# A change to a kernel

A Trainium2 kernel in raw Bass. Each change is traced through the code before it is run; then its result is given, and at the end why.

## The inputs

From the reference program:

~~~python
kernel_name = 'mk_xattn_ffn_d2_seqx_r4_a936d3'
~~~

The reference program's inputs, by name, type and shape:

~~~text
x: float32 [8, 256, 512]
ctx_2048: float32 [8, 256, 512]
mask_Bx1x2048_fk1: float32 [8, 1, 512]
mask_BxSx4224_bf0: bool [8, 256, 1056]
L0_xattn_Wq: float32 [256, 256]
L0_xattn_bq: float32 [256]
L0_xattn_Wk: float32 [256, 256]
L0_xattn_bk: float32 [256]
L0_xattn_Wv: float32 [256, 256]
L0_xattn_bv: float32 [256]
L0_ffn_weight1: bfloat16 [1408, 512]
L0_ffn_weight2: bfloat16 [1408, 512]
L0_ffn_weight3: bfloat16 [512, 1408]
L1_xattn_wq: float32 [512, 512]
L1_xattn_wk: float32 [512, 512]
L1_xattn_wv: float32 [512, 512]
L1_xattn_wo: float32 [512, 512]
L1_ffn_w1: float32 [1408, 512]
L1_ffn_w2: float32 [1408, 512]
L1_ffn_w3: float32 [512, 1408]
~~~

## The kernel

This version passes the check below. Parts that the changes do not touch are left out, as marked.

~~~python
from contextlib import ExitStack
import concourse.bass as bass
from concourse import mybir
F32 = mybir.dt.float32
BF16 = mybir.dt.bfloat16
FP16 = mybir.dt.float16
ALU = mybir.AluOpType
ACT = mybir.ActivationFunctionType
AX = mybir.AxisListType
P = 128
B = 8
S = 256
D = 512
F = 1408
DK = D // P
SK = S // P
# ... lines 17 to 41 left out
def wait(eng, sem, value):
    if isinstance(value, int) and value <= 0:
        return
    eng.wait_ge(sem, value)
# ... lines 46 to 52 left out
    def __init__(self, eng, sem, base=0):
        self.eng, self.sem, self.base, self.n = eng, sem, base, 0
# ... lines 55 to 58 left out
def make_tools(nc, ctx):
    def sb(name, shape, dt):
        return ctx.enter_context(nc.sbuf_tensor(name, shape, dt))
    def ps(name, shape, dt=F32):
        return ctx.enter_context(nc.psum_tensor(name, shape, dt))
    def sem(name):
        return ctx.enter_context(nc.semaphore(name))
    return sb, ps, sem
def weights_block(nc, keep, dram, A):
    early = ExitStack()
    sb, ps, sem = make_tools(nc, early)
# ... lines 70 to 75 left out
    keep["x_in"] = [sem(f"x_in2_{h}") for h in range(2)]
    keep["out_store"] = sem("out_store")
    scope = ExitStack()
    sb, ps, sem = make_tools(nc, scope)
    WIDE = BPP * QB
# ... lines 81 to 110 left out
    wq = keep["x_early"][:].bitcast(BF16)[:, 0:WIDE]
# ... lines 112 to 123 left out
    w_in = [sem(f"w_in{w}") for w in range(3)]
# ... lines 125 to 188 left out
    def sync(sp):
# ... lines 190 to 211 left out
        load(0, 3, FK, w_in[0])
        yield "first weight"
        load(1, 0, FK, w_in[1])
        peaks_round(0)
        load(2, 0, DK, w_in[2])
# ... lines 217 to 232 left out
    def scalar(act):
# ... lines 234 to 241 left out
        for u in range(UNITS):
            w, q = u // 4, u % 4
            act.wait_ge(clipped, u + 1)
            for j in range(NA):
# ... lines 246 to 248 left out
                nc.scalar.activation(sa[:, n % RING_A, :], wn[w][:, UNIT * q:UNIT * (q + 1)], ACT.Sign,
                                     bias=edge[:, j:j + 1]).then_inc(a_made, 1)
# ... lines 251 to 258 left out
    def tensor(pe):
        pe.wait_ge(const_b, 3)
        done = 0
        def side_job(n):
# ... lines 263 to 274 left out
            for e in range(m):
                last = nc.tensor.transpose(pt[:, P * e:P * (e + 1)], wq[:, c0 + P * e:c0 + P * (e + 1)],
# ... lines 277 to 304 left out
    def vector(dve):
        step = Chain(dve, chain)
# ... lines 307 to 311 left out
        def peaks(n):
            w, lo, hi = PEAKS[n]
            dve.wait_ge(w_in[w] if n else w_first, 16)
# ... lines 315 to 318 left out
        def prepare(u):
            w, q = u // 4, u % 4
            part = wn[w][:, UNIT * q:UNIT * (q + 1)]
            by = rpeak[:, w, UB * q:UB * (q + 1)].unsqueeze(2).broadcast_to([P, UB, QB])
# ... lines 323 to 338 left out
        def scalers(r):
# ... lines 340 to 344 left out
            mean_b = mean[:, v0:v1].unsqueeze(2).broadcast_to([SP_P, n, P])
            step(nc.vector.tensor_tensor(cen[:, v0:v1, :], pk[:, v0:v1, :], mean_b, ALU.subtract))
# ... lines 347 to 353 left out
            step(nc.vector.tensor_tensor(dq6, cen6, qf[:, two].unsqueeze(2).broadcast_to([SP_P, 2 * n, QB]), ALU.mult))
            step(nc.vector.tensor_scalar(qs[:, v0:v1, :], dq[:, v0:v1, :], ROUND, ROUND, ALU.add, ALU.subtract))
# ... lines 356 to 358 left out
            step(nc.vector.tensor_tensor(dq6, qs6, rq[:, two].unsqueeze(2).broadcast_to([SP_P, 2 * n, QB]), ALU.mult))
            nc.vector.tensor_tensor(rp[:, v0:v1, :], dq[:, v0:v1, :], mean_b, ALU.add).then_inc(rep_done, 1)
        def dequantise(u):
# ... lines 362 to 368 left out
            out = wq[:, UNIT * q:UNIT * (q + 1)]
            nc.vector.scalar_tensor_tensor(out[:, 0:512].rearrange("p (n e) -> p n e", e=QB),
                                           a[:, 0, :].rearrange("p (n e) -> p n e", e=QB), OFFSET,
                                           by[:, 0:8].unsqueeze(2).broadcast_to([P, 8, QB]), ALU.add, ALU.mult)
            nc.vector.scalar_tensor_tensor(out[:, 512:1408].rearrange("p (a n e) -> p a n e", a=2, e=QB),
                                           a[:, 1:3, 0:448].rearrange("p a (n e) -> p a n e", e=QB), OFFSET,
                                           by[:, 8:22].rearrange("p (a n) -> p a n", a=2).unsqueeze(3)
                                           .broadcast_to([P, 2, 7, QB]), ALU.add, ALU.mult).then_inc(unit_dve, 1)
# ... lines 377 to 404 left out
def attention_scales_of(keep):
    t = keep["att_scales"]
    return t[:, 0:6], t[:, 6:12], t[:, 12:14], t[:, 14:15], t[:, 15:16]
def early_tiles(keep):
    x = keep["x_early"][:, 0:2 * SK * D].rearrange("p (h k d) -> p h k d", h=2, d=D)
    xn = keep["x_early"][:, 2 * SK * D:3 * SK * D].rearrange("p (k d) -> p k d", d=D)
    return x, xn
def head_attention_block(nc, keep, dram, A):
    W = keep["weights"]
    with ExitStack() as ctx:
        ctx.enter_context(W["scope"])
        sb, ps, sem = make_tools(nc, ctx)
        wq = sb("wq", [P, SK, S], F32)
        wk = sb("wk", [P, SK, S], F32)
        wv = sb("wv", [P, SK, S], F32)
        bq = sb("bq", [P, SK], F32)
        bq4 = sb("bq4", [P, SK], F32)
        bk = sb("bk", [P, SK], F32)
        bv = sb("bv", [P, S], F32)
        halfpow = sb("halfpow", [P, SK], F32)
        pjunk = sb("pjunk", [P, 64], F32)
# ... lines 426 to 432 stand in the diff
        mv = sb("mv", [P, SK, 2], F32)
        rstd = sb("rstd", [P, SK], F32)
        mrow = sb("mrow", [P, D], F32)
        mall = sb("mall", [B, D], F32)
        mcol = sb("mcol", [P, DK, B], F32)
        msrc = sb("msrc", [P, DK], F32)
        splits = sb("splits", [P, 6 * D], F32)
        qf = [splits[:, D * i:D * (i + 1)] for i in range(2)]
        qp = [splits[:, D * (2 + i):D * (3 + i)].bitcast(FP16).rearrange("p (r t) -> p r t", r=2) for i in range(2)]
        qb = [splits[:, D * (2 + i):D * (3 + i)].bitcast(BF16).rearrange("p (r t) -> p r t", r=2) for i in range(2)]
        stacks = sb("stacks", [P, 2, NG * D], F32)
        Qs, Ks = (stacks[:, i].bitcast(FP16).rearrange("p (g s t) -> p g s t", g=NG, s=2) for i in range(2))
        Qb, Kb = (stacks[:, i].bitcast(BF16).rearrange("p (g s t) -> p g s t", g=NG, s=2) for i in range(2))
        mrows = sb("mask_rows", [B, 8, D], FP16)
        bks = sb("bks", [P, SK], F32)
        htops = sb("head_tops", [P, 8], F32)
        htop5 = sb("head_top5", [5, 8], F32)
        hbound = sb("head_bound", [P, 8], F32)
        hscale = sb("head_scale", [P, 8], F32)
        prob = W["prob"]
        vst = sb("vst", [P, DK, S], F32)
# ... lines 454 to 460 left out
        x2, xn2 = early_tiles(keep)
        xh, xl = keep["x_parts"][:, 0], keep["x_parts"][:, 1]
        hid_scale, ctx_top = keep["hid_scale"], keep["ctx_top"]
        rep_rows = tgt[0:SP_P, 0, 0:P].bitcast(BF16).rearrange("p (w j) -> p w j", w=2)
        one_row = tgt[0:1, 0, P:2 * P]
        ones5 = tgt[0:5, 0, 2 * P:3 * P]
        rep_top = tgt[0:SP_P, 1, 0:2]
        rep_two = tgt[0:1, 1, 2:4]
        hid_one = tgt[0:1, 1, 4:5]
        tops = tgt[:, 1, 8:13]
        top5 = tgt[0:5, 1, 16:17]
        diag5 = tgt[0:5, 1, 24:29]
        bound = tgt[:, 1, 32:37]
        inv = tgt[:, 1, 40:46]
        scale, unscale, kv_scale, s_scale, o_scale = attention_scales_of(keep)
        raw = [inputs[:].rearrange("p a k d -> p (a k d)"), splits[:, 0:4 * D]]
        turned2 = W["level"][0][:, 0:2, :]
        level = [W["level"][i][:, c, :] for i in range(2) for c in range(3)]
        pA, pB = level[0:3], level[3:6]
        pV, pM = W["pV"], W["pM"]
        mk, mr = xres[0:B, 0, :], xres[0:B, 1, :]
# ... lines 482 to 493 stand in the diff
        filled = [sem(f"filled{i}") for i in range(NG)]
        maxrow = [sem(f"maxrow{i}") for i in range(NG)]
        x_t = A["x"].rearrange("b (k p) d -> b p k d", p=P)
        c_t = A["ctx"].rearrange("b (k p) d -> b p k d", p=P)
        x1_t = dram["x1"].rearrange("b (k p) d -> b p k d", p=P)
        m_row = A["mask"]
        FILL = 16 * 8
        LNCH = 3
        MISC = {
            (0, 0): [("q", 0, 1), ("k", 0, 1)], (0, 1): [("nm", 1, 0), None], (0, 2): [("t", 3, -1), None],
            (0, 3): [("o", 0, -1), ("o", 1, -1)],
            (1, 0): [("q", 1, 1), ("k", 1, 1)], (1, 1): [("nm", 2, 0), None], (1, 2): [("t", 0, 0), None],
            (2, 1): [("nm", 3, 0), None], (2, 2): [("t", 1, 0), None], (2, 3): [("v", 0, 1), ("v", 1, 1)],
            (3, 1): [("nm", 0, 1), None], (3, 2): [("t", 2, 0), None],
        }
        LAST = {(2, 1): [None, ("rep", 0, 0)], (2, 3): [None, ("one", 0, 0)], (3, 0): [("x", 0, 0), None],
                (3, 1): [("top", 0, 0), None], (3, 3): [("spread", 0, 0), None]}
        FIRST = {3: ("mask", 0, 0), 4: ("htop", 0, 0), 5: ("hspread", 0, 0), 6: ("q", 0, 0), 7: ("k", 0, 0), 8: ("q", 1, 0),
                 9: ("k", 1, 0), 10: ("v", 0, 0), 11: ("v", 1, 0)}
        def emptied(kind, i, n):
            if kind == "mask":
# ... lines 515 to 523 left out
            if kind == "t":
                return s["t_done"], 4 * n + i + 1
            if kind == "nm":
                return s["nm_act"], 4 * n + i + 1
# ... lines 528 to 535 left out
            return s["out_done"], 2 * n + i + 2
# ... lines 537 to 548 left out
            if at:
                return here[at - 1], b
            return (PROLOGUE[-1], b) if first else (steady[-1], b - 1)
        block = ctx.enter_context(nc.Block())
        def over_sequences(body):
            for b in range(B):
                body(b, b == 0, b == B - 1, b >= B - 2)
        @block.sync
        def _(sp):
            weights = W["sync"](sp)
            next(weights)
            sp.dma_start(mk, A["mask"].rearrange("b o t -> (b o) t")).then_inc(s["mask_in"], 16)
            sp.dma_start(mall[:], A["mask"].rearrange("b o t -> (b o) t")).then_inc(s["mall_in"], 16)
            next(weights)
            sp.dma_start(xin[:], x_t[0]).then_inc(s["x_in"], 16)
            for t, src in ((wq, "a0wqt"), (wk, "a0wkt"), (wv, "a0wvt")):
                sp.dma_start(t[:], A[src].rearrange("(k p) o -> p k o", p=P)).then_inc(s["w_in"], 16)
            for t, src in ((bq, "a0bq"), (bk, "a0bk")):
                sp.dma_start(t[:], A[src].rearrange("(k p) -> p k", p=P),
                             allow_slow_non_contiguous=True).then_inc(s["w_in"], 16)
            sp.dma_start(bv[:], A["a0bv"].partition_broadcast(P)).then_inc(s["w_in"], 16)
            def load_x(b):
# ... lines 571 to 578 stand in the diff
            def store_parts(b, ot):
                for n, to in enumerate((dram["q"], dram["k"])):
                    sp.wait_ge(s["q_pool"], 4 * b + 2 * ot + n + 1)
                    to = to[b, :, P * ot:P * (ot + 1), :].rearrange("r p t -> p r t")
                    high = to[:, 0:3:2, :] if n else to[:, 0:2, :]
                    sp.dma_start(high, qb[n][:, 0:1, :].broadcast_to([P, 2, D])).then_inc(q_out[n], 16)
                    sp.dma_start(to[:, 2 - n, :], qb[n][:, 1, :]).then_inc(q_out[n], 16)
            def fill(b, g):
                wait(sp, s["b_pe"], 64 * b + 16 * (g + 1) - 64)
                stored = 32 * (2 * b + g // 2 + 1)
                sp.wait_ge(q_out[0], stored)
                sp.wait_ge(q_out[1], stored)
                of = slice(4 * HD * g, 4 * HD * (g + 1))
                for h in range(2):
                    at = HALF * h
                    for to, src in ((Qb, dram["q"]), (Kb, dram["k"])):
                        parts = src[b, :, of, :].rearrange("r (d s h) t -> h r d s t", s=2, h=2)[h]
                        sp.dma_start(to[at:at + MASK_ROW, g, :, :], parts).then_inc(filled[g], 16)
                    rq, rk = dram["rowq"][b], dram["rowk"][b, 0:STACK - MASK_ROW]
                    sp.dma_start(Qb[at + MASK_ROW:at + MAX_ROW, g, :, :],
                                 rq.unsqueeze(1).broadcast_to([MASK_ROWS, 2, D])).then_inc(filled[g], 16)
                    sp.dma_start(Kb[at + MASK_ROW:at + STACK, g, :, :],
                                 rk.unsqueeze(1).broadcast_to([STACK - MASK_ROW, 2, D])).then_inc(filled[g], 16)
            def store_masks():
                rows = mrows[:].bitcast(BF16)
                for to, src, times in ((dram["rowq"][:, 0:3], rows[:, 0:1], 3), (dram["rowq"][:, 3:6], rows[:, 1:2], 3),
# ... lines 605 to 608 left out
                    if times > 1:
                        src = src.broadcast_to([B, times, D])
                    sp.dma_start(to, src).then_inc(s["mask_out"], 16)
            def load_attention_weights():
                sp.wait_ge(s["v_pe"], 2 * B)
                sp.wait_ge(q_out[0], 64 * B)
                sp.wait_ge(q_out[1], 64 * B)
                for i, n in enumerate(WAT):
                    wait(sp, s["topped"], i - 1)
# ... lines 618 to 620 left out
            load_ctx(0)
            next(weights)
            for lo, hi, home in ((0, 4, flat_stacks), (4, 7, splits[:]), (7, 8, homes[7])):
                sp.dma_start(home.rearrange("p (b k d) -> p b k d", k=SK, d=D),
                             A["ctx"][lo:hi].rearrange("b (k p) d -> p b k d", p=P)).then_inc(s["ctx_in"], 16)
            next(weights)
            load_x(1)
            sp.wait_ge(s["mask_done"], 1)
            store_masks()
            sp.wait_ge(s["mask_out"], 16 * 9)
            for ot in range(2):
                store_parts(0, ot)
                fill(0, 2 * ot)
                fill(0, 2 * ot + 1)
            load_ctx(1)
            load_mrow(1)
            def body(b, first, last, ending):
                if b == 4:
                    sp.wait_ge(s["out_store"], 16 * 3)
                    sp.wait_ge(W["turned_act"], W["turns"])
                    for h in range(2):
                        sp.dma_start(x2[:, h], x1_t[h]).then_inc(keep["x_in"][h], 16)
                if last:
# ... lines 644 to 649 stand in the diff
                    fill(b + 1, 0)
                if not first:
                    sp.wait_ge(s["out_done"], 2 * b + 1)
                    sp.dma_start(x1_t[b - 1], xres[:]).then_inc(s["out_store"], 16)
                if not last:
                    store_parts(b + 1, 1)
                    fill(b + 1, 1)
                if not last:
                    fill(b + 1, 2)
                sp.wait_ge(s["out_store"], 16 * (b + 1))
                sp.dma_start(xres[:], x_t[b]).then_inc(s["xr_in"], 16)
                if last:
# ... lines 662 to 668 stand in the diff
            sp.wait_ge(s["out_done"], 2 * B + 1)
            sp.dma_start(x1_t[B - 1], xres[:]).then_inc(s["out_store"], 16)
        @block.tensor
        def _(pe):
            held = []
            def run(kind, i, n):
                if kind == "x":
                    pe.wait_ge(s["max_done"], 64 * B)
                    pe.wait_ge(s["ln_done"], 2 * B + 2)
                    for k in range(DK):
                        for t in range(SK):
                            c = (k % 2) * S + t * P
                            x = nc.tensor.transpose(turned2[:, k // 2, c:c + P], xn2[:, t, P * k:P * (k + 1)], keep["identf"][:])
                    x.then_inc(s["x_turned"], 1)
                    return
                if held:
                    pe.wait_ge(*emptied(*held.pop()))
                held.append((kind, i, n))
                if kind == "mask":
                    pe.wait_ge(s["mall_in"], 16)
                    for tt in range(DK):
                        x = nc.tensor.transpose(pM[:, B * tt:B * (tt + 1)], mall[:, P * tt:P * (tt + 1)],
                                                keep["identf"][0:B, 0:B])
                    x.then_inc(s["mcol_pe"], 1)
                elif kind == "htop":
                    pe.wait_ge(s["htopped"], 5)
                    nc.tensor.matmul(pM[0:5, 0:P], htops[:, 0:5], keep["identf"][:], start=True,
                                     stop=True).then_inc(s["htop_pe"], 1)
                elif kind == "hspread":
                    pe.wait_ge(s["htop_diag"], 1)
                    nc.tensor.matmul(pM[:, 0:5], W["ones"][0:5, :], htop5[:, 1:6], start=True,
                                     stop=True).then_inc(s["hspread"], 1)
                elif kind in "qk":
# ... lines 702 to 709 stand in the diff
                    x.then_inc(s["q_pe"], 1)
                elif kind == "v":
# ... lines 712 to 718 stand in the diff
                    pe.wait_ge(s["av_act"], 4 * n + i + 1)
                    for tt in range(DK):
                        x = nc.tensor.transpose(pM[:, P * tt:P * (tt + 1)], U[:, P * tt:P * (tt + 1)],
                                                keep["identf"][:])
                    x.then_inc(s["t_pe"], 1)
                elif kind == "nm":
                    pe.wait_ge(s["nmp_done"], 4 * n + i + 1)
                    for tt in range(DK):
                        x = nc.tensor.matmul(pM[0:2 * G, P * tt:P * (tt + 1)], nmp[:, :, :, :, tt], keep["identb"][:],
                                             start=True, stop=True)
                    x.then_inc(s["nm_pe"], 1)
                elif kind == "rep":
                    pe.wait_ge(s["rep_peaked"], 1)
                    for w in range(2):
                        x = nc.tensor.matmul(pM[0:1, P * w:P * w + SP_P], rep_top[:, w:w + 1],
                                             keep["identf"][0:SP_P, 0:SP_P], start=True, stop=True)
                    x.then_inc(s["rep_turned"], 1)
                elif kind == "one":
                    pe.wait_ge(s["rep_peaked_one"], 1)
                    pe.wait_ge(s["scale_one"], 1)
                    nc.tensor.matmul(pM[:, 0:1], one_row, hid_one, start=True, stop=True).then_inc(s["scale_all"], 1)
# ... lines 740 to 746 left out
                else:
                    pe.wait_ge(s["t_done"], 4 * n + 4)
# ... lines 749 to 751 left out
                    x.then_inc(s["o_pe"], 1)
            def row_scores(b, g, u):
# ... lines 754 to 756 left out
                wait(pe, s["max_done"], n - 2)
# ... lines 758 to 761 left out
            def column_scores(b, g, c, j):
# ... lines 763 to 765 left out
                wait(pe, s["exp_done"], n - 2)
                rows = slice(HALF * (j % 2), HALF * (j % 2) + STACK)
                nc.tensor.matmul(pB[n % 3], Ks[rows, g, j // 2, P * c:P * (c + 1)], Qs[rows, g, j // 2, :],
                                 start=True, stop=True).then_inc(s["b_pe"], 1)
            def values(b, g, c):
                pe.wait_ge(s["exp_done"], 64 * b + 16 * g + 4 * c + 4)
                if c == 0:
                    wait(pe, s["av_act"], 4 * b + g)
# ... lines 774 to 777 left out
                x.then_inc(s["av_pe"], 1)
            for u in W["tensor"](pe):
                if u == 6:
                    pe.wait_ge(s["w_in"], 96)
# ... lines 782 to 819 left out
        def _(act):
            def q_evac(b, i, which=(0, 1)):
                for n in which:
                    act.wait_ge(s["q_pe"], 4 * b + 2 * i + n + 1)
                    if n == 0:
                        act.wait_ge(s["hscaled"], 1)
                    wait(act, s["q_pool"], 4 * b + 2 * i + n - 1)
                    nc.scalar.activation(qf[n][:], pM[:], ACT.Identity, bias=(bks if n else bq4)[:, i:i + 1],
                                         scale=hscale[:, 2 - n:3 - n]).then_inc(s["q_act"], 1)
            def nm_evac(b, g):
                act.wait_ge(s["nm_pe"], 4 * b + g + 1)
                if g >= 2:
                    act.wait_ge(maxrow[g - 2], 32 * (b + 1))
                else:
                    wait(act, maxrow[g + 2], 32 * b)
                nc.scalar.activation(nrow[g % 2][:], pM[0:2 * G, :], ACT.Copy).then_inc(s["nm_act"], 1)
            def exps(b, g, c, half):
                for j in (2 * half, 2 * half + 1):
                    act.wait_ge(s["b_pe"], 64 * b + 16 * g + 4 * c + j + 1)
                    if j == 0:
                        wait(act, s["av_pe"], 16 * b + 4 * (g - 1) + c + 1)
                    nc.scalar.activation(prob[:, c, j, :], pB[(64 * b + 16 * g + 4 * c + j) % 3], ACT.Exp,
                                         scale=hscale[:, 5:6]).then_inc(s["exp_done"], 1)
            def av_evac(b, g):
                act.wait_ge(s["av_pe"], 16 * b + 4 * g + 4)
                wait(act, s["t_pe"], 4 * b + g)
                nc.scalar.activation(U[:], pV[:], ACT.Copy).then_inc(s["av_act"], 1)
# ... lines 847 to 884 left out
        def _(pool):
            W["gpsimd"](pool)
            carry = Carrier(nc.gpsimd, pjunk)
            nc.gpsimd.memset(halfpow[:], -0.5)
            nc.gpsimd.memset(pjunk[:], 0.0).then_inc(s["const_ln"], 1)
            nc.gpsimd.memset(vt[:], 0.0).then_inc(s["vt_zero"], 1)
            pool.wait_ge(s["vt_zero"], 1)
            nc.gpsimd.memset(vt[:, :, :, :, HD:HD + 1], 1.0).then_inc(s["vt_zero"], 1)
            pool.wait_ge(s["vt_zero"], 2)
            pool.wait_ge(s["const_ln"], 1)
            def ln_pow(b):
                pool.wait_ge(s["ln_var"], b + 1)
                wait(pool, s["ln_done"], 2 * b)
                nc.gpsimd.tensor_tensor(rstd[:], mv[:, :, 1], halfpow[:], ALU.pow).then_inc(s["ln_rstd"], 1)
            def split(b, i, which=(0, 1)):
                for n in which:
# ... lines 901 to 904 left out
                    wait(pool, q_out[n], 32 * (2 * b + i))
                    wait(pool, s["q_pool"], e)
# ... lines 907 to 909 left out
                    nc.gpsimd.tensor_scalar(qp[n][:, 0, :], qf[n], 1.0, 0.0, ALU.mult, ALU.add).then_inc(s["plch"], 1)
                    pool.wait_ge(s["plch"], e + 1)
                    nc.gpsimd.tensor_tensor(qp[n][:, 1, :], qf[n], qp[n][:, 0, :], ALU.subtract).then_inc(s["q_pool"], 1)
            def value_group(b, g):
                if g == 0:
                    pool.wait_ge(s["mcol_set"], 1)
                    wait(pool, s["vt_ready"], 4 * b)
                    nc.gpsimd.tensor_copy(msrc[:], mcol[:, :, b]).then_inc(s["msrc_set"], 1)
                    pool.wait_ge(s["msrc_set"], b + 1)
                    pool.wait_ge(s["v_dve"], 2 * b + 2)
                wait(pool, s["av_pe"], 16 * b + 4 * (g - 1))
                carry()
                for c in range(DK):
                    x = nc.gpsimd.tensor_scalar(vt[:, g % 2, c, :, 0:HD],
                                                vst[:, c, 4 * HD * g:4 * HD * (g + 1)].rearrange("p (j d) -> p j d", d=HD),
                                                msrc[:, c:c + 1], 1.0, ALU.mult, ALU.mult)
                    x.then_inc(s["vt_ready"] if c == DK - 1 else s["vcopy"], 1)
            def max_rows(b, g):
                pool.wait_ge(s["nm_act"], 4 * b + g + 1)
                wait(pool, s["b_pe"], 64 * b + 16 * g - 48)
                for h in range(2):
                    pool.dma_start(Qb[HALF * h + MAX_ROW:HALF * h + STACK, g, :, :],
                                   nrow[g % 2][G * h:G * (h + 1), :].bitcast(BF16)).then_inc(maxrow[g], 16)
            mask_step = Chain(pool, s["mask_chain"])
            def copy(a, src):
                return nc.gpsimd.tensor_scalar(a, src, 1.0, 0.0, ALU.mult, ALU.add)
            def mask_parts(src, n):
# ... lines 937 to 954 stand in the diff
            value_group(0, 0)
            max_rows(0, 0)
            def body(b, first, last, ending):
                for g in range(NG):
                    if not last and g < 2:
                        split(b + 1, g, (0,))
                    if g < NG - 1:
                        max_rows(b, g + 1)
                    elif not last:
                        max_rows(b + 1, 0)
                    if g < NG - 1:
                        value_group(b, g + 1)
                    elif not last:
                        value_group(b + 1, 0)
                    if not last and g < 2:
                        split(b + 1, g, (1,))
                    if g == 2 and not ending:
                        ln_pow(b + 2)
                    if g >= 2 and last:
                        ln_pow(B + g - 2)
            over_sequences(body)
        @block.vector
        def _(dve):
            def ln_stats(b):
                dve.wait_ge(s["x_in"], 16 * (b + 1))
                for k in range(SK):
                    nc.vector.bn_stats(st[:, k, :], xin[:, k, :]).then_inc(s["ln_stat"], 1)
                for k in range(SK):
                    dve.wait_ge(s["ln_stat"], 4 * b + k + 1)
                    carry()
                    nc.vector.bn_aggr(mv[:, k, :], st[:, k, :]).then_inc(s["ln_stat"], 1)
                dve.wait_ge(s["ln_stat"], 4 * b + 4)
                nc.vector.tensor_scalar(mv[:, :, 1], mv[:, :, 1], LN_EPS, None, ALU.add).then_inc(s["ln_var"], 1)
            def dense_norm(h):
                b = B + h
                dve.wait_ge(keep["x_in"][h], 16)
                for k in range(SK):
                    nc.vector.bn_stats(st[:, k, :], x2[:, h, k, :]).then_inc(s["ln_stat"], 1)
                for k in range(SK):
                    dve.wait_ge(s["ln_stat"], 4 * b + k + 1)
                    carry()
                    nc.vector.bn_aggr(mv[:, k, :], st[:, k, :]).then_inc(s["ln_stat"], 1)
                dve.wait_ge(s["ln_stat"], 4 * b + 4)
                nc.vector.tensor_scalar(mv[:, :, 1], mv[:, :, 1], LN_EPS, None, ALU.add).then_inc(s["ln_var"], 1)
                dve.wait_ge(s["ln_rstd"], b + 1)
                if h:
                    dve.wait_ge(s["x_turned"], 1)
                for k in range(SK):
                    nc.vector.tensor_scalar(xn2[:, k, :], x2[:, h, k, :], mv[:, k, 0:1], rstd[:, k:k + 1],
                                            ALU.subtract, ALU.mult).then_inc(s["ln_done"], 1)
            def dense_low():
                dve.wait_ge(s["x_high"], 1)
                nc.vector.scalar_tensor_tensor(xl.rearrange("p k t -> p (k t)"), turned2.rearrange("p a b -> p (a b)"), XS,
                                               xh.rearrange("p k t -> p (k t)"), ALU.mult,
                                               ALU.subtract).then_inc(s["x_low"], 1)
# ... lines 1010 to 1021 left out
            def attention_scales():
# ... lines 1023 to 1027 left out
                step(nc.vector.scalar_tensor_tensor(inv[:, 4:6], bound[:, 0:2], float(D),
                                                    bound[:, 4:5].broadcast_to([P, 2]), ALU.mult, ALU.max))
# ... lines 1030 to 1065 left out
            def ln_apply(b):
                dve.wait_ge(s["ln_rstd"], b + 1)
                wait(dve, s["q_pe"], 4 * b - 1)
                for k in range(SK):
                    nc.vector.tensor_scalar(tgt[:, k, :], xin[:, k, :], mv[:, k, 0:1], rstd[:, k:k + 1],
                                            ALU.subtract, ALU.mult).then_inc(s["ln_done"], 1)
            def head_tops():
                dve.wait_ge(s["w_in"], 96)
                for n, t in enumerate((wq[:].rearrange("p k o -> p (k o)"), wk[:].rearrange("p k o -> p (k o)"), bq[:], bk[:])):
# ... lines 1075 to 1077 left out
                dve.wait_ge(s["ctx_summed"], B)
                nc.vector.tensor_reduce(htops[:, 4:5], ctx_top[:], AX.X, ALU.max).then_inc(s["htopped"], 1)
            def head_top():
                dve.wait_ge(s["htop_pe"], 1)
                nc.vector.tensor_reduce(htop5[:, 0:1], pM[0:5, 0:P], AX.X, ALU.max).then_inc(s["htop_read"], 1)
                dve.wait_ge(s["htop_read"], 1)
                nc.vector.tensor_scalar(htop5[:, 1:6], keep["identf"][0:5, 0:5], htop5[:, 0:1], None,
                                        ALU.mult).then_inc(s["htop_diag"], 1)
            def head_scales():
                step = Chain(dve, s["hs_chain"])
                dve.wait_ge(s["hspread"], 1)
                nc.vector.tensor_scalar(hbound[:, 0:5], pM[:, 0:5], 1.0e-15, None, ALU.max).then_inc(s["hbound_read"], 1)
                dve.wait_ge(s["hbound_read"], 1)
                step(nc.vector.scalar_tensor_tensor(hbound[:, 5:6], hbound[:, 0:1], 8192.0, hbound[:, 2:3], ALU.mult, ALU.add))
                step(nc.vector.scalar_tensor_tensor(hbound[:, 6:7], hbound[:, 4:5], 1.0 * P, hbound[:, 1:2], ALU.mult, ALU.mult))
                step(nc.vector.tensor_tensor(hbound[:, 6:7], hbound[:, 6:7], hbound[:, 3:4], ALU.add))
                step(nc.vector.reciprocal(hbound[:, 5:7], hbound[:, 5:7]))
                bits = hbound[:, 5:7].bitcast(mybir.dt.int32)
                step(nc.vector.tensor_scalar(bits, bits, 0x7F800000, None, ALU.bitwise_and))
                step(nc.vector.tensor_scalar(hscale[:, 0:2], hbound[:, 5:7], 2.0 ** 13, MASK_BY, ALU.mult, ALU.min))
                step(nc.vector.tensor_scalar(hscale[:, 2:3], hscale[:, 0:1], 0.25, None, ALU.mult))
                step(nc.vector.scalar_tensor_tensor(hscale[:, 3:4], hscale[:, 0:1], MASK_BY, hscale[:, 1:2], ALU.mult, ALU.mult))
# ... lines 1100 to 1107 stand in the diff
                    if u == 0:
                        wait(dve, s["nmp_done"], 4 * b + g - 1)
                    h, half, tt = row_unit(u)
                    nc.vector.tensor_reduce(nmx[:, g % 2, h, half, tt:tt + 1], pA[(64 * b + 16 * g + u) % 3], AX.X, ALU.max,
                                            negate=True).then_inc(s["max_done"], 1)
            def max_parts(b, g):
                e = 4 * b + g
                src = nmx[:, g % 2]
                dve.wait_ge(s["max_done"], 16 * (e + 1))
                wait(dve, s["nm_pe"], e)
                nc.vector.tensor_scalar(nmp[:, :, 0], src, 1.0 / MAX_BY, None, ALU.mult).then_inc(s["nm_a"], 1)
                dve.wait_ge(s["nm_a"], e + 1)
                nc.vector.scalar_tensor_tensor(nmp[:, :, 1], src, 1.0 / MAX_BY, nmp[:, :, 0], ALU.mult,
                                               ALU.subtract).then_inc(s["nmp_done"], 1)
            def v_evac(b, i):
                dve.wait_ge(s["v_pe"], 2 * b + i + 1)
                if i == 0:
                    wait(dve, s["vt_ready"], 4 * b)
                for k in range(2):
                    x = nc.vector.tensor_tensor(vst[:, 2 * i + k, :], pM[:, S * k:S * (k + 1)], bv[:], ALU.add)
                    x.then_inc(s["v_dve"] if k else s["dch"], 1)
            def normalise(b, g):
                e = 4 * b + g
                dve.wait_ge(s["t_pe"], e + 1)
                t4 = pM[:].rearrange("p (t j c) -> p t j c", t=DK, c=32)
                nc.vector.reciprocal(rs[:], t4[:, :, :, HD]).then_inc(s["t_a"], 1)
                dve.wait_ge(s["t_a"], 2 * e + 1)
                nc.vector.tensor_tensor(rs[:], rs[:], mcol[:, :, b].unsqueeze(2).broadcast_to([P, DK, G]),
                                        ALU.mult).then_inc(s["t_a"], 1)
                dve.wait_ge(s["t_a"], 2 * e + 2)
                if g == 0:
                    wait(dve, s["o_pe"], 2 * b)
                nc.vector.tensor_tensor(O[:, :, 4 * HD * g:4 * HD * (g + 1)].rearrange("p t (j d) -> p t j d", d=HD),
                                        t4[:, :, :, 0:HD], rs[:].unsqueeze(3).broadcast_to([P, DK, G, HD]),
                                        ALU.mult).then_inc(s["t_done"], 1)
            def residual(b, which=(0, 1)):
                for i in which:
                    if i == 0:
                        dve.wait_ge(s["xr_in"], 16 * (b + 1))
                    dve.wait_ge(s["o_pe"], 2 * b + i + 1)
                    nc.vector.tensor_tensor(xres[:, i, :], pM[:], xres[:, i, :], ALU.add).then_inc(s["out_done"], 1)
            carry = Carrier(nc.vector, vjunk)
            step0 = Chain(dve, s["dch"])
            step0(nc.vector.memset(vjunk[:], 0.0))
            nc.vector.memset(start_junk[:, 0:1], 0.0).then_inc(s["out_done"], 1)
            nc.vector.memset(start_junk[:, 1:2], 0.0).then_inc(s["out_store"], 16)
# ... lines 1154 to 1222 left out
def dense_block(nc, keep, dram, A, out):
    with ExitStack() as ctx:
        ctx.enter_context(keep["early"])
        sb, ps, sem = make_tools(nc, ctx)
        UNIT = FK * D // 4
        wat = {n: sb("w1" + n, [P, 2, DK, D], FP16) for n in ("q", "k", "v", "o")}
        halfpow = sb("halfpow2", [P, 2], F32)
# ... lines 1230 to 1260 left out
        bias = sb("bias", [P, SK], F32)
# ... lines 1262 to 1265 left out
        x_in, stored = keep["x_in"], keep["out_store"]
# ... lines 1267 to 1276 left out
        ln_var = sem("ln_var2")
        ln_rstd = sem("ln_rstd2")
        ln_done = sem("ln_done2")
# ... lines 1280 to 1318 left out
        def find(kind, l, h, i=0):
# ... lines 1320 to 1367 left out
        def _(sp):
# ... lines 1369 to 1372 left out
            def load_chunk(n, again):
# ... lines 1374 to 1379 left out
                for lo, hi, src in runs(n):
                    dst = (wf_again if again else wf)[n % 2][:, lo:hi]
                    if len(src.shape) == 3:
                        dst = dst.rearrange("p (k d) -> p k d", d=D)
                    sp.dma_start(dst, src).then_inc(wf_in[n % 2], 16)
# ... lines 1385 to 1396 left out
            def load_context(it, i):
                wait(sp, ctx_low, 4 * it + i - 1)
                src = (ct_src, c_src)[i // 2][2 * it + i % 2]
                sp.dma_start(stage[i % 2][:].rearrange("p (k n) -> p k n", n=src.shape[-1]), src).then_inc(stage_in[i % 2], 16)
            def body(it, last=False):
# ... lines 1402 to 1408 left out
                for h in range(2):
# ... lines 1410 to 1412 left out
                    if not last:
                        sp.dma_start(x[:, h], x_src[2 * it + 2 + h]).then_inc(x_in[h], 16)
# ... lines 1415 to 1419 left out
        def _(pe):
# ... lines 1421 to 1429 left out
            def turn(it, l, h, ps_, ln_no):
                pe.wait_ge(ln_done, ln_no)
# ... lines 1432 to 1436 left out
            def product(it, job, ps_):
                kind, l, h, i = job
                if kind == "up":
                    if i == 0:
                        wait(pe, dve_did, turn_count("dve", it, l, h))
# ... lines 1442 to 1467 left out
                if kind in "qk":
                    if kind == "k":
                        wait(pe, dve_did, turn_count("dve", it, 1, h))
# ... lines 1471 to 1547 left out
        def _(act):
            def part(it, n, job, count):
                kind, l, h, i = job
                src = bank[n % 4]
                act.wait_ge(made, count)
                flat = src[:].rearrange("p a b -> p (a b)")
                if kind == "turn":
                    y = nc.scalar.activation(xh.rearrange("p k t -> p (k t)"), flat, ACT.Copy, scale=XS)
                elif kind == "up":
                    m = UPS[i][1]
                    wait(act, dve_did, dve_at(it, n) - 1)
                    y = nc.scalar.activation(th[:, 0:m, :], src[:, 0:m, 0:S], ACT.Tanh, scale=0.5 / XS)
                elif kind in ("q", "k", "v", "pt", "av"):
                    y = nc.scalar.activation(halves(kind, h, 0), flat, ACT.Copy, scale=by(kind))
                else:
                    act.wait_ge(dve_did, dve_at(it, n))
                    for t in range(SK):
                        y = nc.scalar.activation(pr[h][:, t, :], src[:, t, :], ACT.Exp, bias=bias[:, t:t + 1],
# ... lines 1566 to 1602 left out
        def _(pool):
            pool.wait_ge(stored, 16 * B + 16)
            nc.gpsimd.memset(halfpow[:], -0.5).then_inc(const, 1)
            pool.wait_ge(const, 1)
            def power(n):
                pool.wait_ge(ln_var, n + 1)
                wait(pool, ln_done, 2 * n)
                nc.gpsimd.tensor_tensor(rstd[:], mv[:, :, 1], halfpow[:], ALU.pow).then_inc(ln_rstd, 1)
# ... lines 1611 to 1614 left out
        def _(dve):
            def norm(it, l, h, step):
                idx = ln_index(it, l, h)
                if l == 0:
                    dve.wait_ge(x_in[h], 16 * (it + 1))
# ... lines 1620 to 1626 left out
                nc.vector.tensor_scalar(mv[:, :, 1], mv[:, :, 1], LN_EPS, None, ALU.add).then_inc(ln_var, 1)
                dve.wait_ge(ln_rstd, idx + 1)
                order = [(0, 0), (0, 1), (1, 0), (1, 1), (2, 0), (2, 1)]
                p = order.index((l, h))
                if p:
                    wait(dve, made, turn_count("made", it, *order[p - 1]))
                else:
                    wait(dve, made, turn_count("made", it, 2, 1) - N if not isinstance(it, int) or it else 0)
                for k in range(SK):
                    nc.vector.tensor_scalar(xn[:, k, :], x[:, h, k, :], mv[:, k, 0:1], rstd[:, k:k + 1],
                                            ALU.subtract, ALU.mult).then_inc(ln_done, 1)
            def part(it, n, job, count, acount, step):
                kind, l, h, i = job
                src = bank[n % 4]
                flat = src[:].rearrange("p a b -> p (a b)")
                if kind == "turn":
                    dve.wait_ge(act_did, acount)
                    nc.vector.scalar_tensor_tensor(xl[:].rearrange("p k t -> p (k t)"), flat, XS,
                                                   xh[:].rearrange("p k t -> p (k t)"), ALU.mult,
                                                   ALU.subtract).then_inc(dve_did, 1)
                elif kind == "up":
                    f0, m = UPS[i]
                    dve.wait_ge(act_did, acount)
                    a, b_ = src[:, 0:m, 0:S], src[:, 0:m, S:2 * S]
                    if i == 0:
                        o = find("down", l, 1 - h)
                        wait(dve, made, made_at(it, o) if h else made_at(it, o) - N)
                    if l == 0:
# ... lines 1655 to 1657 left out
                        nc.vector.scalar_tensor_tensor(hid0[:, 1, f0:f0 + m, :], hv[:, 0:m], hid_scale[:, 0:1],
                                                       hid0[:, 0, f0:f0 + m, :], ALU.mult,
                                                       ALU.subtract).then_inc(dve_did, 1)
                    else:
                        step(nc.vector.scalar_tensor_tensor(ga[:, 0:m], th[:, 0:m], 1.0, b_, ALU.add, ALU.mult))
                        step(nc.vector.tensor_scalar(hid1[:, 0, f0:f0 + m, :], ga[:, 0:m], 0.5 * HS / XS, None, ALU.mult))
                        nc.vector.scalar_tensor_tensor(hid1[:, 1, f0:f0 + m, :], ga[:, 0:m], 0.5 * HS / XS,
                                                       hid1[:, 0, f0:f0 + m, :], ALU.mult,
                                                       ALU.subtract).then_inc(dve_did, 1)
# ... lines 1667 to 1672 left out
                elif kind == "s":
                    dve.wait_ge(made, count)
                    step(nc.vector.tensor_reduce(mx[:], src[:], AX.X, ALU.max, negate=True))
                    nc.vector.tensor_scalar(bias[:], mx[:], s_scale, None, ALU.mult).then_inc(dve_did, 1)
                elif kind in ("q", "k", "v", "pt", "av"):
                    dve.wait_ge(act_did, acount)
                    nc.vector.scalar_tensor_tensor(halves(kind, h, 1), flat, by(kind), halves(kind, h, 0), ALU.mult,
                                                   ALU.subtract).then_inc(dve_did, 1)
                else:
# ... lines 1682 to 1684 left out
                    for t in range(SK):
                        y = nc.vector.scalar_tensor_tensor(x[:, h, t, :], src[:, t, :], rinv[:, t:t + 1], x[:, h, t, :],
# ... lines 1687 to 1689 left out
            def weight_low(n):
                i = WAT.index(n)
                dve.wait_ge(w_high, list(SPLIT_AFTER.values()).index(n) + 1)
                nc.vector.scalar_tensor_tensor(wat[n][:, 1].rearrange("p k e -> p (k e)"), raw[n], scale[:, i:i + 1],
                                               wat[n][:, 0].rearrange("p k e -> p (k e)"), ALU.mult,
                                               ALU.subtract).then_inc(w_low, 1)
            def context_low(it, i):
                dst, c = context(i)
                dve.wait_ge(ctx_high, 4 * it + i + 1)
                nc.vector.scalar_tensor_tensor(dst[:, 1].rearrange("p a b -> p (a b)"), stage[i % 2][:], scale[:, c:c + 1],
                                               dst[:, 0].rearrange("p a b -> p (a b)"), ALU.mult,
                                               ALU.subtract).then_inc(ctx_low, 1)
# ... lines 1702 to 1710 left out
            def ternary(n, step):
# ... lines 1712 to 1715 left out
                nc.vector.scalar_tensor_tensor(out, wf_again[n % 2], thr[:, t:t + 1], out, ALU.is_gt,
                                               ALU.subtract).then_inc(tern, 1)
# ... lines 1718 to 1767 left out
        sb, ps, sem = make_tools(nc, ctx)
# ... lines 1769 to 1796 left out
def kernel(**inputs):
# ... lines 1798 to 1802 left out
    for name, of in list(_INS.items()) + list(_TURNED.items()):
        a = laid_out(name, np.asarray(inputs[of]))
        arrays[f"in_{name}"] = a
        A[name] = nc.dram_tensor(f"in_{name}", a.shape, mybir.dt.from_np(a.dtype), kind="ExternalInput").ap()
# ... lines 1807 to 1810 left out
~~~

## The check

Each version is built for the chip and then run in the instruction-level simulator with its race detector on. The run must end, and the outputs must be finite and agree with the reference within bounds. A version can fail by a data race, a semaphore race, a deadlock, NaN or inf, wrong values, a read of memory that it has not written, or a refusal by the build. The simulator fills memory that was never written with NaN and refuses most reads of bytes that still belong to an earlier tile.

## Change 1, to the kernel above

~~~diff
--- before.py
+++ after.py
@@ -426,7 +426,9 @@
         vjunk = sb("vjunk", [P, 64], F32)
         start_junk = sb("start_junk", [P, 2], F32)
         inputs = sb("inputs", [P, 2, SK, D], F32)
-        xin, cx = inputs[:, 0], inputs[:, 1]
+        xin = inputs[:, 0]
+        cx_other = sb("cx_other", [P, SK, D], F32)
+        cx = [inputs[:, 1], cx_other[:]]
         xres = sb("xres", [P, SK, D], F32)
         tgt = sb("tgt", [P, SK, D], F32)
         st = sb("st", [P, SK, 6], F32)
@@ -482,12 +484,13 @@
         flat_stacks = stacks[:].rearrange("p a n -> p (a n)")
         homes = ([flat_stacks[:, SK * D * i:SK * D * (i + 1)] for i in range(4)]
                  + [splits[:, SK * D * i:SK * D * (i + 1)] for i in range(3)] + [vst[:].rearrange("p k d -> p (k d)")])
-        names = ("w_in const_ln x_in  cx_in cx_read xr_in xr_read out_done out_store ln_stat ln_var ln_rstd ln_done "
+        names = ("w_in const_ln x_in cx_read xr_in xr_read out_done out_store ln_stat ln_var ln_rstd ln_done "
                  "mrow_in mrow_read mall_in mcol_pe mcol_set msrc_set q_pe q_act q_mul q_pool q_store v_pe v_dve vt_ready a_pe max_done "
-                 "nm_a nmp_done nm_pe nm_act b_pe exp_done av_pe av_act t_pe t_a t_done o_pe bias dch plch vt_zero vcopy "
+                 "nm_a nmp_done nm_pe nm_act b_pe exp_done av_pe av_act t_pe t_a t_done o_pe dch plch vt_zero vcopy "
                  "mask_in mask_chain mask_done mask_out rep_in rep_peaked rep_turned rep_read rep_peaked_one scale_chain scale_one scale_all scale_done "
                  "x_turned x_high x_low ctx_in ctx_summed htopped htop_pe htop_read htop_diag hspread hbound_read hs_chain hscaled topped top_pe top_read top_diag top_spread bound_read att_chain ones_set")
         raw_in = [sem(f"raw_in{i}") for i in range(2)]
+        cx_in = [sem(f"cx_in{i}") for i in range(2)]
         s = {n: sem(n) for n in names.split() if n != "out_store"}
         s["out_store"] = keep["out_store"]
         q_out = [sem(f"q_out{i}") for i in range(2)]
@@ -571,8 +574,8 @@
                 wait(sp, s["ln_done"], 2 * b)
                 sp.dma_start(xin[:], x_t[b]).then_inc(s["x_in"], 16)
             def load_ctx(b):
-                wait(sp, s["v_pe"], 2 * b)
-                sp.dma_start(cx[:], c_t[b]).then_inc(s["cx_in"], 16)
+                wait(sp, s["v_pe"], 2 * (b - 1))
+                sp.dma_start(cx[b % 2], c_t[b]).then_inc(cx_in[b % 2], 16)
             def load_mrow(b):
                 wait(sp, s["mrow_read"], 4 * b)
                 sp.dma_start(mrow[:], m_row[b, 0].partition_broadcast(P)).then_inc(s["mrow_in"], 16)
@@ -644,6 +647,7 @@
                     sp.wait_ge(s["q_pe"], 4 * B)
                     sp.dma_start(rep_rows, dram["rep"][0:2].rearrange("w (p j) -> p w j", p=SP_P)).then_inc(s["rep_in"], 16)
                 if not ending:
+                    load_ctx(b + 2)
                     load_x(b + 2)
                 if not last:
                     store_parts(b + 1, 0)
@@ -662,7 +666,6 @@
                     load_attention_weights()
                 if not ending:
                     load_mrow(b + 2)
-                    load_ctx(b + 2)
                 if not last:
                     fill(b + 1, 3)
             over_sequences(body)
@@ -702,8 +705,8 @@
                     if kind == "q":
                         pe.wait_ge(s["ln_done"], 2 * n + 2)
                     else:
-                        pe.wait_ge(s["cx_in"], 16 * (n + 1))
-                    w, src = (wq, tgt) if kind == "q" else (wk, cx)
+                        pe.wait_ge(cx_in[n % 2], 16 * (n // 2 + 1))
+                    w, src = (wq, tgt) if kind == "q" else (wk, cx[n % 2])
                     for k in range(SK):
                         x = nc.tensor.matmul(pM[:], w[:, k, P * i:P * (i + 1)], src[:, k, :],
                                              start=(k == 0), stop=(k == SK - 1))
@@ -712,7 +715,7 @@
                     for sc in range(2):
                         for k in range(SK):
                             x = nc.tensor.matmul(pM[:, S * sc:S * (sc + 1)],
-                                                 cx[:, k, P * (2 * i + sc):P * (2 * i + sc + 1)], wv[:, k, :],
+                                                 cx[n % 2][:, k, P * (2 * i + sc):P * (2 * i + sc + 1)], wv[:, k, :],
                                                  start=(k == 0), stop=(k == SK - 1))
                     x.then_inc(s["v_pe"], 1)
                 elif kind == "t":
@@ -937,18 +940,17 @@
                 mask_step(copy(mrows[:, n, :], src))
                 mask_step(nc.gpsimd.tensor_tensor(src, src, mrows[:, n, :], ALU.subtract))
                 mask_step(copy(mrows[:, n + 1, :], src))
-                mask_step(nc.gpsimd.tensor_tensor(mrows[:, n + 2, :], src, mrows[:, n + 1, :], ALU.subtract))
+                return nc.gpsimd.tensor_tensor(mrows[:, n + 2, :], src, mrows[:, n + 1, :], ALU.subtract)
             nc.gpsimd.memset(mrows[:, 7, :], MAX_BY)
             mask_step(nc.gpsimd.memset(mrows[:, 0, :], 1.0))
             pool.wait_ge(s["mask_in"], 16)
             mask_step(nc.gpsimd.tensor_scalar(mr, mk, -1.0, NEG / MASK_BY, ALU.add, ALU.mult))
-            mask_parts(mr, 1)
+            mask_step(mask_parts(mr, 1))
             ln_pow(0)
             pool.wait_ge(s["hscaled"], 1)
             mask_step(nc.gpsimd.tensor_scalar(mrows[:, 0, :], mrows[:, 0, :], hscale[0:B, 3:4], 1.0, ALU.mult, ALU.mult))
             mask_step(nc.gpsimd.tensor_scalar(mk, mk, hscale[0:B, 3:4], 1.0, ALU.mult, ALU.mult))
-            mask_parts(mk, 4)
-            nc.gpsimd.tensor_copy(msrc[:], halfpow[:, 0:1].broadcast_to([P, DK])).then_inc(s["mask_done"], 1)
+            mask_parts(mk, 4).then_inc(s["mask_done"], 1)
             split(0, 0)
             split(0, 1)
             ln_pow(1)
@@ -1100,8 +1102,7 @@
                 step(nc.vector.reciprocal(hscale[:, 4:5], hscale[:, 3:4]))
                 step(nc.vector.tensor_scalar(hscale[:, 5:6], hscale[:, 4:5], MASK_BY, None, ALU.mult))
                 step(nc.vector.tensor_scalar(bq4[:], bq[:], hscale[:, 2:3], None, ALU.mult))
-                step(nc.vector.tensor_scalar(bks[:], bk[:], hscale[:, 1:2], None, ALU.mult))
-                nc.vector.memset(start_junk[:, 0:1], 0.0).then_inc(s["hscaled"], 1)
+                nc.vector.tensor_scalar(bks[:], bk[:], hscale[:, 1:2], None, ALU.mult).then_inc(s["hscaled"], 1)
             def maxima(b, g, u0, n):
                 for u in range(u0, u0 + n):
                     dve.wait_ge(s["a_pe"], 64 * b + 16 * g + u + 1)
~~~

### Trace

1. The hunks in order.
- Hunk 1: `xin` stays `inputs[:, 0]`; `cx` becomes a list of `inputs[:, 1]` and a new SBUF tensor `cx_other` [P, 2, 512] F32.
- Hunk 2: names `cx_in` and `bias` leave `s`; two semaphores `cx_in0`, `cx_in1` appear.
- Hunk 3: `load_ctx(b)` waits `v_pe >= 2*(b-1)` instead of `2*b`, writes `cx[b % 2]`, increments `cx_in[b % 2]`.
- Hunks 4 and 5: `load_ctx(b + 2)` moves from the end of the sync body to just before `load_x(b + 2)`.
- Hunks 6 and 7: the `k` and `v` matmuls read `cx[n % 2]`; `k` waits `cx_in[n % 2] >= 16*(n//2+1)`.
- Hunk 8: `mask_parts` returns its last instruction unchained; the `tensor_copy` into `msrc` that raised `mask_done` is gone.
- Hunk 9: the `start_junk` memset that raised `hscaled` is gone; the `bks` instruction raises it.

2. New space and shapes. `cx_other` takes 2 × 512 × 4 = 4096 bytes per partition. Most allocations of the weights scope are not printed, so no total can be formed. Both entries are [P, 2, 512] F32 access patterns, the shape of `c_t[b]`, which is [P, SK, D]. The slice `src[:, k, :]` is [128, 512] F32, a legal moving operand into one 2 KiB bank. The stationary `cx[n % 2][:, k, 128 columns]` is as before. The semaphore count stays level: two out, two in.

3. Who writes each buffer before its first read? The loads run as `load_ctx(0)`, `load_ctx(1)`, then `load_ctx(b + 2)` for b = 0..5, because `ending` is `b >= B - 2`. That gives 0, 1, 2, …, 7, each once. Buffer 0 gets batches 0, 2, 4, 6 and buffer 1 gets 1, 3, 5, 7.
 - Batch 0 needs `cx_in[0] >= 16`, batch 1 needs `cx_in[1] >= 16`, batch 4 needs `cx_in[0] >= 48`, batch 7 needs `cx_in[1] >= 64`.
 - Four loads of 16 give exactly 64 on each semaphore, so every threshold is reached by the batch it names.
 - The `v` kind has no wait of its own. `FIRST` places k at 7 and 9 and v at 10 and 11. `MISC` places k at (0,0) and (1,0) and v at (2,3). The TensorE queue thus meets the k wait of the same batch first.

4. Can a load overwrite a buffer still being read? Batch b replaces batch b-2.
 - b = 0 and b = 1 give wait values -2 and 0, which `wait` drops. Buffer 1 has no earlier tenant, and `cx_other` is its own allocation rather than a view of the weights' storage.
 - b = 2 waits `v_pe >= 2`: both v jobs of batch 0.
 - b = 5 waits `v_pe >= 8`: batches 0 to 3.
 - b = 7 waits `v_pe >= 12`: batches 0 to 5.
 Each v job increments at its last matmul, and the Trainium skill's page on TensorE states that matmuls start and complete in program order. The count therefore covers the earlier k reads of that batch too. Buffer reuse is ordered for all eight loads.

5. Could two loads in flight on one semaphore satisfy a wait together? The Trainium skill's DMA page warns of exactly that for a shared semaphore. Batch n+2 on `cx_in[n % 2]` is issued only after `v_pe >= 2*(n+1)`, which follows both k waits for batch n on TensorE. Batches n and n+1, which may overlap, use different semaphores. The split into two is what keeps this sound, and no wait is ambiguous.

6. Does the moved load stall the sync queue? In body 0 it waits `v_pe >= 2`, the count that the old `load_ctx(1)` awaited at nearly the same point, just before `load_mrow(1)`. In body b it waits for v of batch b, a job TensorE runs at (2,3) of body b-1. That job needs k of batch b, whose load was issued in body b-2 or the prologue. The old line waited for v of batch b+1 at the end of body b, so the new wait asks for strictly earlier work. For b = 5 it needs 12, produced in body 4. Nothing required for that count sits behind this wait in the sync program.

7. Other users of the same bytes. `raw[0]` covers all of `inputs`, and `load_attention_weights` writes the raw weights in the last body. It opens with `sp.wait_ge(s["v_pe"], 2 * B)`, which follows every context read. Batch 6, the last load into `inputs[:, 1]`, had landed before its k reads and hence before that wait. `ctx_in` loads go to `stacks`, `splits` and `vst`, not to either buffer. Whether an unprinted line uses `s["cx_in"]`, `s["bias"]` or bare `cx` is not visible.

8. The mask change. For `mask_parts(mr, 1)` the returned instruction is wrapped in `mask_step`, so the chain has the same members. For `mask_parts(mk, 4)` the three first instructions are still chained; the last writes `mrows[:, 6, :]` and raises `mask_done` on its own completion.
 - Does `store_masks` see rows 0 to 6 complete? Rows 1 to 5 and row 0 passed chain steps, row 6 carries the increment.
 - Row 7 is a plain memset without an increment. `mrows` has B = 8 partitions, all on Q7 core 0. The GPSIMD page says a core starts instruction N+1 as it finishes its share of N, so row 7 precedes the chained memset of row 0.
 - The last instruction reads `mk`, a row of `xres`. The sync engine overwrites `xres` with `x_t[0]` only after its own `mask_done` wait earlier in its program.
 - After the last instruction Pool goes to `split(0, 0)`, which writes `qp` from `qf` and touches neither `mrows` nor `mk`.

9. The removed write of `msrc`. Its readers are in `value_group`, where `tensor_copy(msrc[:], mcol[:, :, b])` and a `msrc_set` wait come first at g = 0. Nothing needed the old contents, and a write-after-write pair disappears.

10. The `hscaled` change. Every `hscale` column and `bq4` passed a `step` before `bks`; `bks` raises `hscaled` on completion. ACT waits `hscaled` before the n = 0 evacuation, and n = 1 follows on the same queue; Pool waits before reading `hscale[0:B, 3:4]`. No printed DVE instruction reads `bks`. `start_junk[:, 0:1]` is still written at start-up for `out_done`, whose counts do not move.

11. Weighing. The riskiest new access is the early DMA into `cx[b % 2]` while TensorE works on the other context; `wait(sp, s["v_pe"], 2 * (b - 1))` closes it against the previous tenant and `cx_in[n % 2]` against early reads. What remains is the unformed space total and the unprinted uses of the retired names. The forecast is a pass.

Verdict before the run: it passes the check (chance of passing: 90 in 100).

### Result

The version passed the check. It also gave the right result on a Trainium2 chip.

## Why change 1 passed

A near version failed with a semaphore race:

~~~text
SemaphoreRace: PE (I-1664) waits for semaphore $138 cx_in >= 32, which can be met by SP (I-154) (incremented it to 32) and also by SP (I-158) (incremented it to 48): on hardware the wait may pass after either.
~~~

From that version to this one:

~~~diff
--- before.py
+++ after.py
@@ -485,5 +485,5 @@
         homes = ([flat_stacks[:, SK * D * i:SK * D * (i + 1)] for i in range(4)]
                  + [splits[:, SK * D * i:SK * D * (i + 1)] for i in range(3)] + [vst[:].rearrange("p k d -> p (k d)")])
-        names = ("w_in const_ln x_in  cx_in cx_read xr_in xr_read out_done out_store ln_stat ln_var ln_rstd ln_done "
+        names = ("w_in const_ln x_in cx_read xr_in xr_read out_done out_store ln_stat ln_var ln_rstd ln_done "
                  "mrow_in mrow_read mall_in mcol_pe mcol_set msrc_set q_pe q_act q_mul q_pool q_store v_pe v_dve vt_ready a_pe max_done "
                  "nm_a nmp_done nm_pe nm_act b_pe exp_done av_pe av_act t_pe t_a t_done o_pe dch plch vt_zero vcopy "
@@ -491,4 +491,5 @@
                  "x_turned x_high x_low ctx_in ctx_summed htopped htop_pe htop_read htop_diag hspread hbound_read hs_chain hscaled topped top_pe top_read top_diag top_spread bound_read att_chain ones_set")
         raw_in = [sem(f"raw_in{i}") for i in range(2)]
+        cx_in = [sem(f"cx_in{i}") for i in range(2)]
         s = {n: sem(n) for n in names.split() if n != "out_store"}
         s["out_store"] = keep["out_store"]
@@ -575,5 +576,5 @@
             def load_ctx(b):
                 wait(sp, s["v_pe"], 2 * (b - 1))
-                sp.dma_start(cx[b % 2], c_t[b]).then_inc(s["cx_in"], 16)
+                sp.dma_start(cx[b % 2], c_t[b]).then_inc(cx_in[b % 2], 16)
             def load_mrow(b):
                 wait(sp, s["mrow_read"], 4 * b)
@@ -705,5 +706,5 @@
                         pe.wait_ge(s["ln_done"], 2 * n + 2)
                     else:
-                        pe.wait_ge(s["cx_in"], 16 * (n + 1))
+                        pe.wait_ge(cx_in[n % 2], 16 * (n // 2 + 1))
                     w, src = (wq, tgt) if kind == "q" else (wk, cx[n % 2])
                     for k in range(SK):
~~~

The riskiest point is that context loads now run ahead. `load_ctx(b)` waits only `v_pe >= 2 * (b - 1)`, so `load_ctx(2)` may be issued once batch 0's two v jobs are done. Nothing then shows that TensorE has met batch 1's k wait.

In the near version every load raised one `cx_in`. Batch 1's wait, `16 * (n + 1)` = 32, stood beside batch 1's load (to 32) and batch 2's load (to 48). The message names that pair: PE (I-1664) against SP (I-154) and SP (I-158). The rule behind the message, for loads that each add 16 to one semaphore: an increment that a wait does not count must be ordered after the wait or after the increments that the wait counted, and batch 2's is ordered after neither. The Trainium skill's DMA page gives the chip side: engines finish independently, so a second DMA's early completions can fill the count while the first is incomplete.

Here `then_inc(cx_in[b % 2], 16)` and `pe.wait_ge(cx_in[n % 2], 16 * (n // 2 + 1))` divide the loads by parity. The next load on the same semaphore, batch n+2, waits `v_pe >= 2 * (n + 1)`, reached only after batch n's k and v jobs on TensorE. So one load at a time can meet each wait. That same wait protects the old contents of `cx[b % 2]`.

The trace in hindsight. Step 5 decided it: batches n and n+1 may be in flight together but use different semaphores, while batch n+2 must follow batch n's k waits. That is the defect the near version shows. The recount agrees: four loads per semaphore reach 64, batch 4 needs 48, batch 7 needs 64, and `cx_other` takes 4096 bytes per partition.

The result settles two open doubts: the space total fits, and no left-out line broke over `s["cx_in"]`, `s["bias"]` or the old `cx`. Step 8 leaned on the left-out body of `Chain`, and step 6 on the left-out TensorE scheduling. The chip run gave the right result for this version; no chip run of the near version is shown.

To carry over. When a buffer is doubled and its loads are issued earlier, check whether two loads can now be in flight on one semaphore: each load that a wait does not count must be ordered after that wait or after the loads that it counts, for instance by one semaphore per buffer whose next load waits for the buffer's readers.
